# A change to a kernel

A Trainium2 kernel in Tile for eight cores. Each change is traced through the code before it is run; then its result is given, and at the end why.

## The inputs

From the reference program:

~~~python
kernel_name = 'mk_prb_d1_jaxref_r4_87a0d9'
~~~

The reference program's inputs, by name, type and shape, before any split over the cores:

~~~text
L0_attn_x: bfloat16 [2, 2048, 256]
L0_attn_Wq: bfloat16 [256, 256]
L0_attn_bq: bfloat16 [256]
L0_attn_Wk: bfloat16 [256, 256]
L0_attn_bk: bfloat16 [256]
L0_attn_Wv: bfloat16 [256, 256]
L0_attn_bv: bfloat16 [256]
L0_attn_Wo: bfloat16 [256, 256]
L0_attn_bo: bfloat16 [256]
L0_attn_relative_k: bfloat16 [511, 16]
L0_attn_relative_v: bfloat16 [511, 16]
L0_ffn_router_w: bfloat16 [8, 256]
L0_ffn_gate_w: bfloat16 [8, 256, 512]
L0_ffn_gate_b: bfloat16 [8, 512]
L0_ffn_up_w: bfloat16 [8, 256, 512]
L0_ffn_up_b: bfloat16 [8, 512]
L0_ffn_down_w: bfloat16 [8, 512, 256]
L0_ffn_down_b: bfloat16 [8, 256]
~~~

## The kernel

This version passes the check below. Parts that the changes do not touch are left out, as marked.

~~~python
import numpy as np
import concourse.bass as bass
from concourse import mybir
BF = mybir.dt.bfloat16
F32 = mybir.dt.float32
I32 = mybir.dt.int32
ALU = mybir.AluOpType
ACT = mybir.ActivationFunctionType
AX = mybir.AxisListType
ENG = mybir.EngineType
NB = 16
NCH = 8
UMIN = -796
TW = 1308
WMIN = -831
A1W = 768
NW1 = 448
NW2 = 708
EXT = 1535
E_PRO = 4
SUM_LO, SUM_HI = 1e-25, 1e25
def input_shard_spec():
    return {"L0_attn_x": ("core_a", None, None)}
def band_kind(c, rb):
    lo, hi = 256 * c, 256 * c + 255
    if rb * 128 - hi > 255:
        return 1
    if rb * 128 + 127 - lo < -766:
        return -1
    return 0
def consts():
    parts = []
    parts.append(np.eye(128))
    bc = np.zeros((128, 128))
# ... lines 35 to 48 stand in the diff
    for q in range(128):
        k, h2 = q % 32, (q // 32) % 2
        for kind in range(3):
# ... lines 52 to 57 stand in the diff
    parts.append(m8)
    parts.append(np.ones((128, 1)))
    return np.concatenate(parts, axis=1).astype(np.float32)
def kernel(tc, ins, outs):
    nc = tc.nc
    out = outs[0]
    x = ins["L0_attn_x"]
    q64 = (nc.sync.partition_id() % 4) * 64
    relk = ins["L0_attn_relative_k"]
    relv = ins["L0_attn_relative_v"]
    CT = nc.inline_tensor(consts(), name="consts_tab")
    per_cm = tc.sbuf_pool(name="per", bufs=1)
    per = per_cm.__enter__()
    work_cm = tc.sbuf_pool(name="work", bufs=2)
    work = work_cm.__enter__()
    dram_cm = tc.tile_pool(name="dram", bufs=1, space=bass.MemoryType.DRAM)
    dram = dram_cm.__enter__()
    w_cm = tc.sbuf_pool(name="wts", bufs=2)
    wpool = w_cm.__enter__()
    pro_cm = tc.sbuf_pool(name="pro", bufs=1)
    pro = pro_cm.__enter__()
    pp_cm = tc.psum_pool(name="pp", bufs=8)
    pp = pp_cm.__enter__()
    xo = per.tile([128, 4, 256], BF, name="xo")
# ... lines 82 to 88 stand in the diff
        wsb[nme] = pro.tile([128, 2, 256], BF, name="w_" + nme)
    xb = pro.tile([128, NB, 256], BF, name="xb")
    def load_w(nme):
        nc.sync.dma_start(out=wsb[nme][:], in_=ins["L0_attn_" + nme].rearrange("(o p) d -> p o d", p=128))
    load_w("Wq")
    nc.sync.dma_start(out=xb[:, 0:4], in_=x[0, 0:512].rearrange("(b p) d -> p b d", p=128))
    load_w("Wk")
    for i in range(1, 4):
        nc.sync.dma_start(out=xb[:, 4 * i:4 * i + 4], in_=x[0, 512 * i:512 * i + 512].rearrange("(b p) d -> p b d", p=128))
    load_w("Wv")
    rel8 = pro.tile([8, 2, 16], BF, name="rel8")
    rel2 = pro.tile([2, 16], BF, name="rel2")
    for a, t in ((0, 0), (1, 510)):
        nc.scalar.dma_start(out=rel8[:, a], in_=relk[t:t + 1].to_broadcast([8, 16]))
        nc.scalar.dma_start(out=rel2[a:a + 1], in_=relk[t:t + 1])
    bqp = pro.tile([8, 2, 16], BF, name="bqp")
# ... lines 105 to 110 stand in the diff
    nc.sync.dma_start(out=gub[:, 0], in_=ins["L0_ffn_gate_b"].rearrange("e (f p) -> (e f) p", p=128))
    nc.sync.dma_start(out=gub[:, 1], in_=ins["L0_ffn_up_b"].rearrange("e (f p) -> (e f) p", p=128))
    rk_sb = pro.tile([128, 4, 16], BF, name="rk_sb")
    nc.sync.dma_start(out=rk_sb[:, 0:3], in_=relk[0:384].rearrange("(t p) k -> p t k", p=128))
    nc.sync.dma_start(out=rk_sb[0:127, 3], in_=relk[384:511])
    bv3 = pro.tile([128, 256], BF, name="bv3")
    nc.sync.dma_start(out=bv3[:], in_=ins["L0_attn_bv"][:].unsqueeze(0).to_broadcast([128, 256]))
    rv2 = pro.tile([128, 2, 16], BF, name="rv2")
    for a, t in ((0, 0), (1, 510)):
        nc.sync.dma_start(out=rv2[:, a], in_=relv[t:t + 1].to_broadcast([128, 16]))
    experts = {}
    def load_expert(e):
        gw = wpool.tile([128, 2, 512], BF, name="gw")
        uw = wpool.tile([128, 2, 512], BF, name="uw")
        dw = wpool.tile([128, 4, 256], BF, name="dw")
        nc.sync.dma_start(out=gw[:], in_=ins["L0_ffn_gate_w"][e].rearrange("(k p) f -> p k f", p=128))
        nc.sync.dma_start(out=uw[:], in_=ins["L0_ffn_up_w"][e].rearrange("(k p) f -> p k f", p=128))
        nc.sync.dma_start(out=dw[:], in_=ins["L0_ffn_down_w"][e].rearrange("(k p) f -> p k f", p=128))
        experts[e] = (gw, uw, dw)
    load_expert(0)
    ext_v = dram.tile([EXT, 16], BF, name="ext_v")
    nc.sync.dma_start(out=ext_v[0:257], in_=relv[0:1].to_broadcast([257, 16]))
    nc.sync.dma_start(out=ext_v[257:768], in_=relv[:, :])
    nc.sync.dma_start(out=ext_v[768:1279], in_=relv[:, :])
    nc.sync.dma_start(out=ext_v[1279:1535], in_=relv[510:511].to_broadcast([256, 16]))
    load_expert(1)
    load_w("Wo")
    dbo = pro.tile([9, 256], BF, name="dbo")
    nc.sync.dma_start(out=dbo[0:8], in_=ins["L0_ffn_down_b"][:, :])
# ... lines 140 to 156 stand in the diff
        mv = pro.tile([128, n, 2], F32, name="mv%d" % n, bufs=3)
        for j in range(n):
            st = pro.tile([128, 6], F32, name="bnst", bufs=4)
            nc.vector.bn_stats(st[:], src[:, j])
            nc.vector.bn_aggr(mv[:, j], st[:])
        ve = pro.tile([128, n], F32, name="ve%d" % n, bufs=3)
        nc.vector.tensor_scalar_add(ve[:], mv[:, :, 1], 1e-5)
        rs = pro.tile([128, n], F32, name="rs%d" % n, bufs=3)
        nc.gpsimd.tensor_tensor(rs[:], ve[:], eps[:].to_broadcast([128, n]), op=ALU.pow)
        nm = pro.tile([128, n], F32, name="nm%d" % n, bufs=3)
        nc.vector.scalar_tensor_tensor(nm[:], mv[:, :, 0], -1.0, rs[:], ALU.mult, ALU.mult)
        return mv, rs, nm
    def psum(shape, dt=F32):
        return pp.tile(shape, dt, name="pp")
    mvo, rso, nmo = ln_stats(xo, 4)
    xn_o = pro.tile([128, 4, 256], BF, name="xn_o")
    for t in range(4):
        nc.vector.tensor_scalar(xn_o[:, t], xo[:, t], mvo[:, t, 0:1], rso[:, t:t + 1], ALU.subtract, ALU.mult)
    xnT = per.tile([128, 2, 512], BF, name="xnT")
    pt = psum([128, 2, 512], BF)
    for kt in range(2):
        for t in range(4):
            nc.tensor.transpose(pt[:, kt, 128 * t:128 * t + 128], xn_o[:, t, 128 * kt:128 * kt + 128], ident)
    nc.scalar.copy(xnT[:], pt[:])
    def wT(nme):
        pt = psum([128, 2, 256], BF)
        for o in range(2):
            for kt in range(2):
                nc.tensor.transpose(pt[:, kt, 128 * o:128 * o + 128], wsb[nme][:, o, 128 * kt:128 * kt + 128], ident)
        return pt
    rp = pro.tile([2, 8, 16], BF, name="rp")
    nc.vector.tensor_copy(rp[:], rel2[:].unsqueeze(1).to_broadcast([2, 8, 16]))
    bqd = pro.tile([8, 2, 2, 32], F32, name="bqd")
    nc.vector.memset(bqd[:], 0.0)
    bqr = pro.tile([8, 2, 2, 16], F32, name="bqr")
    nc.vector.tensor_tensor(bqr[:], bqp[:].unsqueeze(2).to_broadcast([8, 2, 2, 16]), rel8[:].unsqueeze(1).to_broadcast([8, 2, 2, 16]), op=ALU.mult)
    bqs = pro.tile([8, 2, 2], F32, name="bqs")
    nc.vector.reduce_sum(bqs[:], bqr[:], axis=AX.X)
    for a in range(2):
        nc.vector.tensor_copy(bqd[:, a, :, 0:16], bqp[:])
        nc.vector.tensor_copy(bqd[:, a, :, 16:20:2], bqs[:])
# ... lines 198 to 214 stand in the diff
    nc.vector.tensor_copy(rcol[:], ptb[:])
# ... lines 216 to 222 stand in the diff
    wvT = pro.tile([128, 2, 256], BF, name="wvT")
    nc.gpsimd.memset(wkP[:], 0.0)
    nc.gpsimd.memset(wqP[:], 0.0)
    pt = wT("Wq")
    v = pt[:].rearrange("p a (h k) -> p (a h) k", h=16)
    nc.vector.tensor_copy(wqP[:].rearrange("p a h k -> p (a h) k")[:, :, 0:16], v)
    nc.scalar.copy(wqR[:].rearrange("p a h r k -> p (a h) r k"), v.unsqueeze(2).to_broadcast([128, 32, 2, 16]))
    pr = psum([128, 2, 16, 2])
    for kt in range(2):
        for o in range(2):
            nc.tensor.matmul(pr[:, kt, 8 * o:8 * o + 8], wsb["Wq"][:, o, 128 * kt:128 * kt + 128], Rsel[:], start=True, stop=True)
    nc.vector.tensor_copy(wqP[:].rearrange("p a h k -> p (a h) k")[:, :, 16:20:2], pr[:].rearrange("p a h v -> p (a h) v"))
    pt = wT("Wk")
    nc.vector.tensor_copy(wkP[:].rearrange("p a h k -> p (a h) k")[:, :, 0:16], pt[:].rearrange("p a (h k) -> p (a h) k", h=16))
# ... lines 237 to 244 stand in the diff
            for hf in range(2):
                rhs = xnT[:, kt].rearrange("p (c f l) -> p c f l", c=8, f=2)[:, :, hf, :]
# ... lines 247 to 254 stand in the diff
        nc.tensor.transpose(pt[:, 128 * t:128 * t + n], rk_sb[0:n, t], ident[0:n, 0:n])
    extT = pro.tile([16, EXT + 1], BF, name="extT")
    nc.vector.tensor_copy(extT[:, 257:768], pt[:, 0:511])
    nc.vector.tensor_copy(extT[:, 768:1279], pt[:, 0:511])
    nc.vector.tensor_copy(extT[:, 0:257], pt[:, 0:1].to_broadcast([16, 257]))
    nc.vector.tensor_copy(extT[:, 1279:1536], pt[:, 510:511].to_broadcast([16, 257]))
    ext_k = dram.tile([16, EXT + 1], BF, name="ext_k")
    nc.sync.dma_start(out=ext_k[:], in_=extT[:])
    T = per.tile([128, TW], BF, name="T")
    for hf in range(2):
        for i in range(4):
            r0 = 64 * hf + 16 * i
            nc.sync.dma_start(out=T[r0:r0 + 16, :], in_=ext_k[:, bass.ds(227 - 32 * hf - i - q64, TW)])
    Kb = per.tile([128, 4, 2048], BF, name="Kb")
    Km = per.tile([128, 4, 2048], BF, name="Km")
    Vb = per.tile([128, NB, 288], BF, name="Vb")
    Vl = per.tile([128, 8, 288], BF, name="Vl")
    Vh = per.tile([128, 12, 288], BF, name="Vh")
    for vt in (Vb, Vh, Vl):
        nc.gpsimd.memset(vt[:, :, 16:272:17], 1.0)
        nc.gpsimd.memset(vt[:, :, 272:288], 1.0)
    bvl = bv3[:].rearrange("p (h k) -> p h k", h=16)
    rvb = [rv2[:, a].unsqueeze(1).to_broadcast([128, 16, 16]) for a in range(2)]
    def vview(vt, k):
        return vt[:, k, 0:272].rearrange("p (h k) -> p h k", h=16)[:, :, 0:16]
    for g4 in range(4):
        mv, rs, nm = ln_stats(xb[:, 4 * g4:4 * g4 + 4], 4)
        xn = pro.tile([128, 4, 256], BF, name="xn", bufs=2)
        for j in range(4):
            if j < 3:
                nc.scalar.activation(xn[:, j], xb[:, 4 * g4 + j], ACT.Identity, bias=nm[:, j:j + 1], scale=rs[:, j:j + 1])
            else:
                nc.gpsimd.tensor_scalar(xn[:, j], xb[:, 4 * g4 + j], mv[:, j, 0:1], rs[:, j:j + 1], ALU.subtract, ALU.mult)
        xbT = pro.tile([128, 2, 512], BF, name="xbT", bufs=2)
        pt = psum([128, 2, 512], BF)
        for kt in range(2):
            for j in range(4):
                nc.tensor.transpose(pt[:, kt, 128 * j:128 * j + 128], xn[:, j, 128 * kt:128 * kt + 128], ident)
        nc.vector.tensor_copy(xbT[:], pt[:])
        cs = slice(512 * g4, 512 * g4 + 512)
        for tt in range(4):
            pk = psum([128, 512])
            for kt in range(2):
                nc.tensor.matmul(pk[:], wkP[:, kt, 4 * tt:4 * tt + 4, :].rearrange("p h k -> p (h k)"), xbT[:, kt], start=kt == 0, stop=kt == 1)
            nc.scalar.activation(Kb[:, tt, cs], pk[:], ACT.Identity, bias=kbias[:, tt:tt + 1], scale=0.25)
        nc.sync.dma_start(out=Km[64:128, :, cs], in_=Kb[0:64, :, cs])
        nc.sync.dma_start(out=Km[0:64, :, cs], in_=Kb[64:128, :, cs])
        for j in range(4):
            rb = 4 * g4 + j
            pv = psum([128, 256])
            for kt in range(2):
                nc.tensor.matmul(pv[:], xbT[:, kt, 128 * j:128 * j + 128], wvT[:, kt], start=kt == 0, stop=kt == 1)
            nc.vector.tensor_tensor(vview(Vb, rb), pv[:].rearrange("p (h k) -> p h k", h=16), bvl, op=ALU.add)
            if rb >= 4:
                nc.gpsimd.tensor_tensor(vview(Vh, rb - 4), vview(Vb, rb), rvb[1], op=ALU.add)
    Qb = per.tile([128, 8, 8, 16, 4], BF, name="Qb")
    for h in range(16):
        pq = psum([128, 8, 8, 2])
        for kt in range(2):
            for hf in range(2):
                for j in range(2):
                    rhs = xnT[:, kt].rearrange("p (c f g j i) -> p c f g j i", c=8, f=2, g=8, j=2)[:, :, hf, :, j, :]
                    r0 = 64 * hf + 32 * j
                    nc.tensor.matmul(pq[r0:r0 + 32], wqR[:, kt, h].rearrange("p r k -> p (r k)"), rhs, start=kt == 0, stop=kt == 1)
        for j in range(2):
            nc.vector.scalar_tensor_tensor(
                Qb[:, :, :, h, 2 * j:2 * j + 2].rearrange("p c g i -> p (c g) i"), pq[:].rearrange("p c g i -> p (c g) i"), bias[:, 16 + h:17 + h],
                mq[:, 2 * j:2 * j + 2].unsqueeze(1).to_broadcast([128, 64, 2]), ALU.add, ALU.mult)
    pt = psum([128, 64], BF)
    for a in range(2):
        nc.tensor.transpose(pt[:, 32 * a:32 * a + 32], gub[:, a], ident[0:32, 0:32])
    gu = per.tile([128, 64], F32, name="gu")
    nc.vector.tensor_copy(gu[:], pt[:])
    gbh = per.tile([128, 32], F32, name="gbh")
    nc.vector.tensor_scalar_mul(gbh[:], gu[:, 0:32], 0.5)
    xnf = pro.tile([128, 4, 256], F32, name="xnf")
    for t in range(4):
        nc.gpsimd.tensor_scalar(xnf[:, t], xo[:, t], mvo[:, t, 0:1], rso[:, t:t + 1], ALU.subtract, ALU.mult)
    xnTf = pro.tile([128, 2, 512], F32, name="xnTf")
    for kt in range(2):
        pt = psum([128, 512])
        for t in range(4):
            nc.tensor.transpose(pt[:, 128 * t:128 * t + 128], xnf[:, t, 128 * kt:128 * kt + 128], identf)
        nc.scalar.copy(xnTf[:, kt], pt[:])
# ... lines 339 to 341 left out
    pt = psum([128, 2, 8])
    for kt in range(2):
        nc.tensor.transpose(pt[:, kt], rwf[:, 128 * kt:128 * kt + 128], identf[0:8, 0:8])
    nc.vector.tensor_copy(rwT[:], pt[:])
    pw = per.tile([128, 4, 8], F32, name="pw")
    lg = pro.tile([128, 4, 8], F32, name="lg")
    pt = psum([128, 4, 8])
    for t in range(4):
        for kt in range(2):
            nc.tensor.matmul(pt[:, t], xnTf[:, kt, 128 * t:128 * t + 128], rwT[:, kt], start=kt == 0, stop=kt == 1)
# ... lines 352 to 356 left out
    nc.vector.tensor_tensor(ex[:], lg[:], top[:, :, 0:1].to_broadcast([128, 4, 8]), op=ALU.subtract)
    nc.scalar.activation(ex[:], ex[:], ACT.Exp)
    mk = pro.tile([128, 4, 8], F32, name="mk")
    nc.vector.tensor_tensor(mk[:], lg[:], top[:, :, 1:2].to_broadcast([128, 4, 8]), op=ALU.is_ge)
    z = pro.tile([128, 4, 2], F32, name="z")
    nc.vector.reduce_sum(z[:, :, 0:1], ex[:], axis=AX.X)
    nc.vector.tensor_tensor(ex[:], ex[:], mk[:], op=ALU.mult)
    nc.vector.reduce_sum(z[:, :, 1:2], ex[:], axis=AX.X)
    den = pro.tile([128, 4, 1], F32, name="den")
    nc.vector.scalar_tensor_tensor(den[:], z[:, :, 0:1], 1e-9, z[:, :, 1:2], ALU.mult, ALU.add)
    nc.vector.reciprocal(den[:], den[:])
    pf = pro.tile([128, 4, 9], F32, name="pf")
    nc.vector.memset(pf[:], 1.0)
    nc.vector.tensor_tensor(pf[:, :, 0:8], ex[:], den[:].to_broadcast([128, 4, 8]), op=ALU.mult)
    nc.vector.tensor_scalar_mul(pw[:], pf[:, :, 0:8], 0.5)
    dbf = pro.tile([9, 256], F32, name="dbf")
    nc.vector.tensor_copy(dbf[:], dbo[:])
    y = per.tile([128, 4, 256], F32, name="y")
    pfT = pro.tile([9, 4, 128], F32, name="pfT")
    pt = psum([9, 4, 128])
    for t in range(4):
        nc.tensor.transpose(pt[:, t], pf[:, t], identf)
    nc.vector.tensor_copy(pfT[:], pt[:])
    for t in range(4):
        pt = psum([128, 256])
        nc.tensor.matmul(pt[:], pfT[:, t], dbf[:], start=True, stop=True)
        nc.vector.tensor_tensor(y[:, t], pt[:], xo[:, t], op=ALU.add)
    woc = pro.tile([128, 2, 16, 32], BF, name="woc")
    nc.gpsimd.memset(woc[:], 0.0)
    nc.gpsimd.tensor_copy(woc[:].rearrange("p o h k -> p (o h) k")[:, :, 0:16], wsb["Wo"][:].rearrange("p o (h k) -> p (o h) k", h=16))
    woP = per.tile([128, 4, 256], BF, name="woP")
    pt = psum([128, 4, 256], BF)
    for hb in range(4):
        for o in range(2):
# ... lines 391 to 429 stand in the diff
    evf = ext_v[:].rearrange("a k -> (a k)")
    def load_A(dst, w0, n):
        base = evf[bass.ds((192 + w0 - q64) * 16, n * 16)]
        src = bass.AP(base.tensor, base.offset, [[16, 128], [1, n * 16]], runtime_checks=base.runtime_checks, dep_tracking_offset=base.dep_tracking_offset)
        nc.sync.dma_start(out=dst, in_=src)
    A1 = per.tile([128, NW1 * 16], BF, name="A1")
    load_A(A1[:], A1W, NW1)
    pp_cm.__exit__(None, None, None)
    pro_cm.__exit__(None, None, None)
    late_cm = tc.sbuf_pool(name="late", bufs=1, reuse_waits="tile")
# ... lines 440 to 459 stand in the diff
            for hf in range(2):
                K = Kb if p % 2 == hf else Km
# ... lines 462 to 468 stand in the diff
                u = 128 * rb - 256 * c - 4 * g - UMIN
                for hf in range(2):
                    nc.tensor.matmul(
                        s[:, hf, :, 4 * g:4 * g + 4], T[64 * hf:64 * hf + 64, u:u + 128],
# ... lines 473 to 545 stand in the diff
        pc = misc([1, 1])
        nc.tensor.matmul(pc[:], ok[:, 1:2], onesf, start=True, stop=True)
        cnt = work.tile([1, 1], I32, name="cnt")
# ... lines 549 to 601 stand in the diff
            nc.vector.tensor_tensor(yo[:, t], y[:, t], yat[:, t], op=ALU.add)
        every = late.tile([128, 8, n * 256], BF, name="every%d" % n)
        with tc.collective(replica_groups=[list(range(8))], shared_outs=[every[:]], sems=1) as cc:
            (recv,) = cc.sems
            cc.remote_dma_broadcast_einops(every[:], yo[:, ts[0]:ts[0] + n].rearrange("p t d -> p (t d)"), remote_sem=recv, repeat="R p f -> S p R f")
            cc.wait_inc(recv, 16, acquire=[every[:]])
        ov = out[:, :, :].rearrange("b (t c q r) d -> b t c r q d", t=4, c=2, q=4)
        k = 0
        for i, t in enumerate(ts):
            for ch in range(2):
                for b in range(2):
# ... lines 613 to 648 stand in the diff
        cm.__exit__(None, None, None)
~~~

## The check

Each version is built for the chip and then run in the instruction-level simulator with its race detector on. The run must end, and the outputs must be finite and agree with the reference within bounds. A version can fail by a data race, a semaphore race, a deadlock, NaN or inf, wrong values, a read of memory that it has not written, or a refusal by the build. The simulator fills memory that was never written with NaN and refuses most reads of bytes that still belong to an earlier tile. Tile gives a tile its slot at its first write; tiles of one tag take their slots in the order in which the code first writes them, while other ready work may be reordered; a deadlock over slots is found when the kernel is built.

## Change 1, to the kernel above

~~~diff
--- before.py
+++ after.py
@@ -35,14 +35,14 @@
     for m in range(128):
         bc[32 * (m // 32) + 16, m] = 1.0
     parts.append(bc)
-    s = np.zeros((128, 4, 32))
+    s = np.zeros((128, 2, 32))
     for q in range(128):
-        s[q, q // 32, q % 16] = 1.0
-    parts.append(s.reshape(128, 128))
-    mr = np.zeros((128, 2))
+        s[q, q // 64, q % 16] = 1.0
+    parts.append(s.reshape(128, 64))
+    mr = np.zeros((128, 4))
     mq = np.zeros((128, 4))
     for q in range(128):
-        mr[q, 1 - (q % 32) // 16] = 1.0
+        mr[q, 3 - (q % 64) // 16] = 1.0
         mq[q, (q % 64) // 16] = 1.0
     parts += [mr, mq]
     mk = np.zeros((128, 3, 2))
@@ -52,6 +52,12 @@
             if k < 16 or (kind == 0 and k == 16) or (kind == 2 and k == 18):
                 mk[q, kind, h2] = 1.0
     parts.append(mk.reshape(128, 6))
+    m32 = np.zeros((128, 2))
+    for q in range(128):
+        for a in range(2):
+            if q % 32 < 16 or q % 32 == 16 + 2 * a:
+                m32[q, a] = 1.0
+    parts.append(m32)
     m8 = np.zeros((128, 8))
     for q in range(128):
         m8[q, q // 16] = 1.0
@@ -82,7 +88,7 @@
     for ch in range(2):
         src = x[0].rearrange("(t c r) d -> c r t d", t=4, c=2, r=256)[ch]
         nc.sync.dma_start(out=xo[64 * ch:64 * ch + 64], in_=src[bass.ds(q64, 64)])
-    cf = per.tile([128, 405], F32, name="cf")
+    cf = per.tile([128, 345], F32, name="cf")
     nc.scalar.dma_start(out=cf[:], in_=CT[:, :])
     wsb = {}
     for nme in ("Wq", "Wk", "Wv", "Wo"):
@@ -105,6 +111,8 @@
     nc.scalar.dma_start(out=bqp[:], in_=ins["L0_attn_bq"].rearrange("(t h k) -> t h k", t=8, h=2))
     bkk = pro.tile([4, 4, 16], BF, name="bkk")
     nc.scalar.dma_start(out=bkk[:], in_=ins["L0_attn_bk"].rearrange("(t h k) -> t h k", t=4, h=4))
+    bq44 = pro.tile([4, 4, 16], BF, name="bq44")
+    nc.scalar.dma_start(out=bq44[:], in_=ins["L0_attn_bq"].rearrange("(t h k) -> t h k", t=4, h=4))
     bq16 = pro.tile([16, 16], BF, name="bq16")
     nc.scalar.dma_start(out=bq16[:], in_=ins["L0_attn_bq"].rearrange("(h k) -> h k", h=16))
     gub = pro.tile([32, 2, 128], BF, name="gub")
@@ -140,17 +148,18 @@
     nc.sync.dma_start(out=dbo[8:9], in_=ins["L0_attn_bo"][:].unsqueeze(0))
     rw = pro.tile([8, 256], BF, name="rw")
     nc.sync.dma_start(out=rw[:], in_=ins["L0_ffn_router_w"][:, :])
-    cb = per.tile([128, 405], BF, name="cb")
+    cb = per.tile([128, 345], BF, name="cb")
     nc.vector.tensor_copy(cb[:], cf[:])
     identf = cf[:, 0:128]
     ident = cb[:, 0:128]
     bcb = cb[:, 128:256]
-    ssel = cb[:, 256:384].rearrange("p (j m) -> p j m", j=4)
-    mr = cb[:, 384:386]
-    mq = cb[:, 386:390]
-    mkf = cf[:, 390:396].rearrange("p (k h) -> p k h", k=3)
-    m8 = cf[:, 396:404]
-    onesf = cf[:, 404:405]
+    ssel = cb[:, 256:320].rearrange("p (j m) -> p j m", j=2)
+    mr = cb[:, 320:324]
+    mq = cb[:, 324:328]
+    mkf = cf[:, 328:334].rearrange("p (k h) -> p k h", k=3)
+    m32 = cf[:, 334:336]
+    m8 = cf[:, 336:344]
+    onesf = cf[:, 344:345]
     eps = per.tile([128, 1], F32, name="eps")
     nc.vector.memset(eps[:], -0.5)
     def ln_stats(src, n):
@@ -198,17 +207,25 @@
     bkd = pro.tile([4, 4, 32], F32, name="bkd")
     nc.vector.memset(bkd[:], 4.0)
     nc.vector.tensor_copy(bkd[:, :, 0:16], bkk[:])
+    bqf = pro.tile([4, 4, 32], F32, name="bqf")
+    nc.vector.memset(bqf[:], 0.0)
+    nc.vector.tensor_copy(bqf[:, :, 0:16], bq44[:])
+    bqr4 = pro.tile([4, 4, 2, 16], F32, name="bqr4")
+    nc.vector.tensor_tensor(bqr4[:], bq44[:].unsqueeze(2).to_broadcast([4, 4, 2, 16]), rel8[0:4].unsqueeze(1).to_broadcast([4, 4, 2, 16]), op=ALU.mult)
+    bqs4 = pro.tile([4, 4, 2], F32, name="bqs4")
+    nc.vector.reduce_sum(bqs4[:], bqr4[:], axis=AX.X)
+    nc.vector.tensor_copy(bqf[:, :, 16:20:2], bqs4[:])
     bq4 = pro.tile([16, 8, 16], F32, name="bq4")
     nc.vector.tensor_copy(bq4[:], bq16[:].unsqueeze(1).to_broadcast([16, 8, 16]))
     ptf = psum([128, 32])
     nc.tensor.transpose(ptf[:, 0:8], bqd[:].rearrange("t a h k -> t (a h k)"), identf[0:8, 0:8])
     nc.tensor.transpose(ptf[:, 8:12], bkd[:].rearrange("t h k -> t (h k)"), identf[0:4, 0:4])
+    nc.tensor.transpose(ptf[:, 12:16], bqf[:].rearrange("t h k -> t (h k)"), identf[0:4, 0:4])
     nc.tensor.transpose(ptf[:, 16:32], bq4[:].rearrange("h r k -> h (r k)"), identf[0:16, 0:16])
     ptb = psum([128, 2], BF)
     nc.tensor.transpose(ptb[:], rp[:].rearrange("t h k -> t (h k)"), ident[0:2, 0:2])
     bias = per.tile([128, 32], F32, name="bias")
-    nc.vector.tensor_copy(bias[:, 0:12], ptf[:, 0:12])
-    nc.vector.tensor_copy(bias[:, 16:32], ptf[:, 16:32])
+    nc.vector.tensor_copy(bias[:], ptf[:])
     kbias = per.tile([128, 4], F32, name="kbias")
     nc.vector.tensor_scalar_mul(kbias[:], bias[:, 8:12], 0.25)
     rcol = pro.tile([128, 2], F32, name="rcol")
@@ -216,7 +233,7 @@
     Rsel = pro.tile([128, 8, 2], BF, name="Rsel")
     nc.vector.tensor_tensor(Rsel[:], m8.unsqueeze(2).to_broadcast([128, 8, 2]), rcol[:].unsqueeze(1).to_broadcast([128, 8, 2]), op=ALU.mult)
     bm = pro.tile([128, 6, 8], F32, name="bm")
-    nc.vector.tensor_tensor(bm[:], bias[:, 0:8].unsqueeze(1).to_broadcast([128, 6, 8]), cf[:, 390:396].unsqueeze(2).to_broadcast([128, 6, 8]), op=ALU.mult)
+    nc.vector.tensor_tensor(bm[:], bias[:, 0:8].unsqueeze(1).to_broadcast([128, 6, 8]), cf[:, 328:334].unsqueeze(2).to_broadcast([128, 6, 8]), op=ALU.mult)
     wqP = pro.tile([128, 2, 16, 32], BF, name="wqP")
     wkP = pro.tile([128, 2, 16, 32], BF, name="wkP")
     wqR = pro.tile([128, 2, 16, 2, 16], BF, name="wqR")
@@ -237,8 +254,8 @@
     pt = wT("Wv")
     nc.scalar.copy(wvT[:], pt[:])
     Qk = per.tile([128, 8, 8, 2, 32], BF, name="Qk")
-    Ql = per.tile([128, 8, 4, 2, 32], BF, name="Ql")
-    Qh = per.tile([128, 8, 6, 2, 32], BF, name="Qh")
+    Qm = per.tile([128, 8, 8, 2, 32], BF, name="Qm")
+    Qf = per.tile([128, 2, 4, 512], BF, name="Qf")
     for p in range(8):
         pq = psum([128, 8, 32])
         for kt in range(2):
@@ -247,8 +264,14 @@
                 nc.tensor.matmul(pq[64 * hf:64 * hf + 64], wqP[:, kt, 2 * p:2 * p + 2].rearrange("p h k -> p (h k)"), rhs, start=kt == 0, stop=kt == 1)
         for h2 in range(2):
             nc.vector.tensor_scalar(Qk[:, p, :, h2, :], pq[:], bias[:, p:p + 1], mkf[:, 1, h2:h2 + 1], ALU.add, ALU.mult)
-            nc.scalar.activation(Qh[:, p, :, h2, :], pq[:, 0:6], ACT.Identity, bias=bm[:, 4 + h2, p:p + 1], scale=mkf[:, 2, h2:h2 + 1])
-            nc.scalar.activation(Ql[:, p, :, h2, :], pq[:, 4:8], ACT.Identity, bias=bm[:, h2, p:p + 1], scale=mkf[:, 0, h2:h2 + 1])
+            nc.scalar.activation(Qm[:, p, 0:8:2, h2, :], pq[:, 0:8:2], ACT.Identity, bias=bm[:, 4 + h2, p:p + 1], scale=mkf[:, 2, h2:h2 + 1])
+            nc.scalar.activation(Qm[:, p, 1:8:2, h2, :], pq[:, 1:8:2], ACT.Identity, bias=bm[:, h2, p:p + 1], scale=mkf[:, 0, h2:h2 + 1])
+    for hb in range(4):
+        pq = psum([128, 512])
+        for kt in range(2):
+            nc.tensor.matmul(pq[:], wqP[:, kt, 4 * hb:4 * hb + 4].rearrange("p h k -> p (h k)"), xnT[:, kt], start=kt == 0, stop=kt == 1)
+        for a in range(2):
+            nc.vector.tensor_scalar(Qf[:, a, hb], pq[:], bias[:, 12 + hb:13 + hb], m32[:, a:a + 1], ALU.add, ALU.mult)
     pt = psum([16, 512], BF)
     for t in range(4):
         n = 128 if t < 3 else 127
@@ -391,39 +414,39 @@
             nc.tensor.transpose(pt[:, hb, 128 * o:128 * o + 128], woc[:, o, 4 * hb:4 * hb + 4, :].rearrange("p h k -> p (h k)"), ident)
     nc.vector.tensor_copy(woP[:], pt[:])
     hts = {}
-    def ffn_up(e, f, pm):
+    def ffn_up(e, f, pm, t0, n):
         gw, uw, _ = experts[e]
-        if f == 0:
+        if f == 0 and t0 == 0:
             hts[e] = work.tile([128, 4, 512], BF, name="hT", bufs=1)
         hT = hts[e]
-        pg = pm([128, 512])
-        for kt in range(2):
-            nc.tensor.matmul(pg[:], gw[:, kt, 128 * f:128 * f + 128], xnT[:, kt], start=kt == 0, stop=kt == 1)
-        pu = pm([128, 512])
-        for kt in range(2):
-            nc.tensor.matmul(pu[:], uw[:, kt, 128 * f:128 * f + 128], xnT[:, kt], start=kt == 0, stop=kt == 1)
+        pgu = [pm([128, 512]), pm([128, 512])] if n == 512 else [pm([128, 2, 256])] * 2
+        pg, pu = (pgu[0][:], pgu[1][:]) if n == 512 else (pgu[0][:, 0], pgu[0][:, 1])
+        for w, po in ((gw, pg), (uw, pu)):
+            for kt in range(2):
+                nc.tensor.matmul(po, w[:, kt, 128 * f:128 * f + 128], xnT[:, kt, t0:t0 + n], start=kt == 0, stop=kt == 1)
+        j = 4 * e + f
         th = work.tile([128, 512], BF, name="th")
-        j = 4 * e + f
-        nc.scalar.activation(th[:], pg[:], ACT.Tanh, bias=gbh[:, j:j + 1], scale=0.5)
-        t1 = work.tile([128, 512], BF, name="t1")
-        nc.gpsimd.tensor_scalar_add(t1[:], th[:], 1.0)
+        nc.scalar.activation(th[:, 0:n], pg, ACT.Tanh, bias=gbh[:, j:j + 1], scale=0.5)
+        ub = work.tile([128, 512], BF, name="ub")
+        nc.vector.tensor_scalar_add(ub[:, 0:n], pu, gu[:, 32 + j:33 + j])
         a1 = work.tile([128, 512], BF, name="a1")
-        nc.vector.scalar_tensor_tensor(a1[:], pg[:], gu[:, j:j + 1], t1[:], ALU.add, ALU.mult)
-        nc.vector.scalar_tensor_tensor(hT[:, f], pu[:], gu[:, 32 + j:33 + j], a1[:], ALU.add, ALU.mult)
+        nc.vector.scalar_tensor_tensor(a1[:, 0:n], pg, gu[:, j:j + 1], ub[:, 0:n], ALU.add, ALU.mult)
+        nc.vector.scalar_tensor_tensor(hT[:, f, t0:t0 + n], th[:, 0:n], 1.0, a1[:, 0:n], ALU.add, ALU.mult)
     def ffn_down(e, tp, pm):
         dw = experts[e][2]
         hT = hts[e]
-        for t in (2 * tp, 2 * tp + 1):
-            pd = pm([128, 256])
+        pd = pm([128, 2, 256])
+        for i in range(2):
+            t = 2 * tp + i
             for f in range(4):
-                nc.tensor.matmul(pd[:], hT[:, f, 128 * t:128 * t + 128], dw[:, f], start=f == 0, stop=f == 3)
-            nc.vector.scalar_tensor_tensor(y[:, t], pd[:], pw[:, t, e:e + 1], y[:, t], ALU.mult, ALU.add)
-    def ffn_quanta(e, pm):
-        return [lambda f=f: ffn_up(e, f, pm) for f in range(4)] + [lambda tp=tp: ffn_down(e, tp, pm) for tp in range(2)]
+                nc.tensor.matmul(pd[:, i], hT[:, f, 128 * t:128 * t + 128], dw[:, f], start=f == 0, stop=f == 3)
+            nc.vector.scalar_tensor_tensor(y[:, t], pd[:, i], pw[:, t, e:e + 1], y[:, t], ALU.mult, ALU.add)
+    def ffn_quanta(e, pm, n):
+        return [lambda f=f, t0=t0: ffn_up(e, f, pm, t0, n) for t0 in range(0, 512, n) for f in range(4)] + [lambda tp=tp: ffn_down(e, tp, pm) for tp in range(2)]
     for e in range(E_PRO):
         if e >= 2:
             load_expert(e)
-        for qn in ffn_quanta(e, psum):
+        for qn in ffn_quanta(e, psum, 512):
             qn()
     for rb in range(8):
         nc.gpsimd.tensor_tensor(vview(Vl, rb), vview(Vb, rb), rvb[0], op=ALU.add)
@@ -440,20 +463,24 @@
     late = late_cm.__enter__()
     ps_s_cm = tc.psum_pool(name="ps_s", bufs=2)
     ps_s = ps_s_cm.__enter__()
-    ps_v_cm = tc.psum_pool(name="ps_v", bufs=2)
+    ps_v_cm = tc.psum_pool(name="ps_v", bufs=1)
     ps_v = ps_v_cm.__enter__()
-    ps_m_cm = tc.psum_pool(name="ps_m", bufs=2)
+    ps_m_cm = tc.psum_pool(name="ps_m", bufs=1)
     ps_m = ps_m_cm.__enter__()
     A2 = late.tile([128, NW2 * 16], BF, name="A2")
     load_A(A2[:], 0, NW2)
     yat = late.tile([128, 4, 256], F32, name="yat")
     yo = late.tile([128, 4, 256], BF, name="yo")
-    rng = late.tile([128, NCH, 2], F32, name="rng")
+    rng = late.tile([128, 4, 2], F32, name="rng")
     def misc(shape, dt=F32):
         return ps_m.tile(shape, dt, name="m")
-    def scores(c, rb):
+    def far(cc, rb):
+        ks = [band_kind(2 * cc + a, rb) for a in range(2)]
+        return ks[0] if ks[0] == ks[1] else 0
+    def scores_band(c, rb):
         kind = band_kind(c, rb)
-        Q, c0 = ((Ql, c - 4), (Qk, c), (Qh, c))[kind + 1]
+        assert kind == 0 or (kind == 1) == (c % 2 == 0)
+        Q = Qm if kind else Qk
         s = ps_s.tile([128, 2, 16, 32], F32, name="s")
         sf = s[:].rearrange("p f h l -> p f (h l)")
         for p in range(8):
@@ -462,7 +489,7 @@
                 nc.tensor.matmul(
                     sf[:, hf, 64 * p:64 * p + 64],
                     K[64 * hf:64 * hf + 64, p // 2, 128 * rb:128 * rb + 128],
-                    Q[64 * hf:64 * hf + 64, p, c0].rearrange("p a b -> p (a b)"),
+                    Q[64 * hf:64 * hf + 64, p, c].rearrange("p a b -> p (a b)"),
                     start=p == 0, stop=p == 7 and kind != 0, skip_group_check=True)
         if kind == 0:
             for g in range(8):
@@ -473,73 +500,146 @@
                         Qb[64 * hf:64 * hf + 64, c, g].rearrange("p h i -> p (h i)"),
                         start=False, stop=g == 7, skip_group_check=True)
         return s
-    def soft(s, name="P", bufs=8):
-        P = late.tile([128, 2, 16, 32], BF, name=name, bufs=bufs)
-        nc.scalar.activation(P[:].rearrange("p f h l -> p (f h l)"), s[:].rearrange("p f h l -> p (f h l)"), ACT.Exp)
+    def scores_far(cc, rb, jp):
+        a = 0 if far(cc, rb) < 0 else 1
+        s = ps_s.tile([128, 2, 4, 128], F32, name="s")
+        for hb in range(4):
+            for j2 in range(2):
+                r0 = 32 * (2 * jp + j2)
+                nc.tensor.matmul(s[:, j2, hb], Kb[r0:r0 + 32, hb, 128 * rb:128 * rb + 128], Qf[r0:r0 + 32, a, hb, 128 * cc:128 * cc + 128],
+                                 start=hb == 0, stop=hb == 3, skip_group_check=True, tile_position=(r0, 0))
+        return s
+    def flat(ap):
+        return ap.rearrange("p a b c -> p (a b c)")
+    def step_scores(cc, rb, use):
+        for i in range(2):
+            use(i, scores_far(cc, rb, i) if far(cc, rb) else scores_band(2 * cc + i, rb))
+    def step_exp(cc, rb, name="P", bufs=4):
+        P = late.tile([128, 2, 1024], BF, name=name, bufs=bufs)
+        step_scores(cc, rb, lambda i, s: nc.scalar.activation(P[:, i], flat(s[:]), ACT.Exp))
         return P
-    def pv_unit(c, rb, P, avr):
-        kind = band_kind(c, rb)
-        V, k0 = ((Vl, rb), (Vb, rb), (Vh, rb - 4))[kind + 1]
+    def alloc_acc():
+        return ps_v.tile([128, 512], F32, name="av"), [ps_v.tile([128, 512], F32, name="ar%d" % i) for i in range(2)]
+    bands = [[rb for rb in range(NB) if band_kind(c, rb) == 0] for c in range(NCH)]
+    def step_pv(cc, rb, P, acc):
+        av, ar = acc
+        f = far(cc, rb)
         for h in range(16):
             ct, hb = h % 4, h // 4
-            nc.tensor.matmul(avr[32 * ct:32 * ct + 32, 64 * hb:64 * hb + 64], V[:, k0, 17 * h:17 * h + 32], P[:, :, h, :],
-                             start=rb == 0 and hb == 0, stop=False, skip_group_check=True)
-        if kind == 0:
-            for m in range(8):
-                for j in range(4):
-                    l0 = 16 * j + 2 * m
-                    w = 128 * rb - 256 * c - l0 - 1 - WMIN
-                    At, w = (A1, w - A1W) if w >= A1W else (A2, w)
-                    nc.tensor.matmul(avr[32 * j:32 * j + 32, 256 + 32 * m:256 + 32 * m + 32], At[:, 16 * w:16 * w + 32],
-                                     P[:, j // 2, :, l0 % 32:l0 % 32 + 2],
-                                     start=False, stop=False, skip_group_check=True)
-    ats = {}
-    def fin1(c, avr):
-        o2 = work.tile([128, 8, 16, 2], BF, name="o2")
-        nc.vector.tensor_tensor(o2[:].rearrange("p m h i -> p (m h) i"), avr[:, 256:512].rearrange("p (a i) -> p a i", i=2), mr.unsqueeze(1).to_broadcast([128, 128, 2]), op=ALU.mult)
-        return o2
-    def fin2(c, avr, o2):
-        for hb in range(4):
+            if f:
+                V, k0 = (Vl, rb) if f < 0 else (Vh, rb - 4)
+                runs = [(V, k0, P[:].rearrange("p i n -> p (i n)")[:, 512 * ct + 128 * hb:512 * ct + 128 * hb + 128], 0, 128)]
+            else:
+                ks = [band_kind(2 * cc + i, rb) for i in range(2)]
+                Pv = P[:].rearrange("p i (f h l) -> p i f h l", f=2, h=16)
+                if ks[0] == ks[1]:
+                    runs = [(Vb, rb, Pv.rearrange("p i f h l -> p (i f) h l")[:, :, h, :], 0, 128)]
+                else:
+                    runs = []
+                    for i in range(2):
+                        V, k0 = ((Vl, rb), (Vb, rb), (Vh, rb - 4))[ks[i] + 1]
+                        runs.append((V, k0, Pv[:, i, :, h, :], 64 * i, 64))
+            for V, k0, rhs, o, n in runs:
+                nc.tensor.matmul(av[32 * ct:32 * ct + 32, 128 * hb + o:128 * hb + o + n], V[:, k0, 17 * h:17 * h + 32], rhs,
+                                 start=rb == 0 and hb == 0 and o == 0, stop=False, skip_group_check=True)
+        for i in range(2):
+            c = 2 * cc + i
+            if band_kind(c, rb) == 0:
+                Pv = P[:, i].rearrange("p (f h l) -> p f h l", f=2, h=16)
+                for g in range(8):
+                    for hf in range(2):
+                        w = 128 * rb - 256 * c - 32 * hf - 4 * g - 3 - WMIN
+                        At, w = (A1, w - A1W) if w >= A1W else (A2, w)
+                        nc.tensor.matmul(ar[i][64 * hf:64 * hf + 64, 64 * g:64 * g + 64], At[:, 16 * w:16 * w + 64], Pv[:, hf, :, 4 * g:4 * g + 4],
+                                         start=rb == bands[c][0] and g == 0, stop=rb == bands[c][-1], skip_group_check=True)
+    def finish_steps(cc, acc):
+        av, ar = acc
+        st = {}
+        o2 = work.tile([128, 2, 8, 16, 4], BF, name="o2", bufs=1)
+        for i in range(2):
+            nc.vector.tensor_tensor(o2[:, i].rearrange("p g h i -> p (g h) i"), ar[i][:].rearrange("p (a i) -> p a i", i=4), mr.unsqueeze(1).to_broadcast([128, 128, 4]), op=ALU.mult)
+        def fin2():
+            for hb in range(4):
+                for hf in range(2):
+                    for ct in range(4):
+                        h = 4 * hb + ct
+                        for i in range(2):
+                            o = 128 * hb + 64 * i + 32 * hf
+                            nc.tensor.matmul(av[32 * ct:32 * ct + 32, o:o + 32], ssel[:, hf], o2[:, i, :, h, :], start=False, stop=True, skip_group_check=True)
+            hi = work.tile([128, 512], BF, name="hi", bufs=1)
+            nc.vector.tensor_copy(hi[:], av[:])
+            lo = work.tile([128, 512], BF, name="lo", bufs=1)
+            nc.vector.tensor_tensor(lo[:], av[:], hi[:], op=ALU.subtract)
+            st["hl"] = hi, lo
+        def fin3():
+            pb = misc([128, 512])
+            nc.tensor.matmul(pb[:], bcb, st["hl"][0][:], start=True, stop=False)
+            nc.tensor.matmul(pb[:], bcb, st["hl"][1][:], start=False, stop=True)
+            rc = work.tile([128, 512], F32, name="rc", bufs=1)
+            nc.vector.reciprocal(rc[:], pb[:])
+            st["at"] = work.tile([128, 4, 128], BF, name="at", bufs=1)
+            nc.vector.tensor_tensor(st["at"][:].rearrange("p b l -> p (b l)"), av[:], rc[:], op=ALU.mult)
+            nc.vector.reduce_max(rng[:, cc, 0:1], rc[:], axis=AX.X)
+            nc.vector.tensor_reduce(rng[:, cc, 1:2], rc[:], axis=AX.X, op=ALU.min)
+        def fin4():
+            py = misc([128, 256])
+            for hb in range(4):
+                nc.tensor.matmul(py[:], st["at"][:, hb], woP[:, hb], start=hb == 0, stop=hb == 3)
+            nc.vector.tensor_copy(yat[:, cc], py[:])
+        return [fin2, fin3, fin4]
+    mrow = dram.tile([NCH, 1024], BF, name="mrow")
+    def redo(cc):
+        mx = late.tile([128, 2, 2, 16, 32], BF, name="mx")
+        for rb in range(NB):
+            def upd(i, s):
+                if far(cc, rb):
+                    for j2 in range(2):
+                        for k in range(2):
+                            for hf in range(2):
+                                d = mx[:, k, hf, 2 * i + j2:16:4, :]
+                                v = s[:, j2, :, 64 * k + 32 * hf:64 * k + 32 * hf + 32]
+                                if rb == 0:
+                                    nc.vector.tensor_copy(d, v)
+                                else:
+                                    nc.vector.tensor_tensor(d, v, d, op=ALU.max)
+                else:
+                    d, v = flat(mx[:, i]), flat(s[:])
+                    if rb == 0:
+                        nc.vector.tensor_copy(d, v)
+                    else:
+                        nc.vector.tensor_tensor(d, v, d, op=ALU.max)
+            step_scores(cc, rb, upd)
+        for k in range(2):
+            c = 2 * cc + k
+            m8t = work.tile([128, 8], F32, name="m8t", bufs=1)
+            pt = misc([128, 1024], BF)
+            mf = flat(mx[:, k])
+            for b in range(8):
+                nc.tensor.transpose(pt[:, 128 * b:128 * b + 128], mf[:, 128 * b:128 * b + 128], ident)
+            nc.vector.reduce_max(m8t[:], pt[:].rearrange("p (k r) -> p k r", k=8), axis=AX.X)
+            mn = work.tile([128, 8], BF, name="mn", bufs=1)
+            nc.vector.tensor_scalar_mul(mn[:], m8t[:], -1.0)
+            nc.sync.dma_start(out=mrow[c].rearrange("(b p) -> p b", p=128), in_=mn[:])
+            src = mrow[c:c + 1].rearrange("o (f p a l) -> o f p a l", f=2, p=8, a=2)
+            for hf in range(2):
+                for h2 in range(2):
+                    r = 32 * (2 * hf + h2) + 17
+                    for Q in (Qk, Qm):
+                        nc.sync.dma_start(out=Q[r:r + 1, :, c, h2, :], in_=src[:, hf, :, h2, :])
+            srcf = mrow[c:c + 1].rearrange("o (f b j l) -> o f b j l", f=2, b=4, j=4)
             for j in range(4):
-                for ct in range(4):
-                    h = 4 * hb + ct
-                    nc.tensor.matmul(avr[32 * ct:32 * ct + 32, 64 * hb + 16 * j:64 * hb + 16 * j + 16], ssel[:, j], o2[:, :, h, :],
-                                     start=False, stop=True, skip_group_check=True)
-        hi = work.tile([128, 256], BF, name="hi")
-        nc.vector.tensor_copy(hi[:], avr[:, 0:256])
-        lo = work.tile([128, 256], BF, name="lo")
-        nc.vector.tensor_tensor(lo[:], avr[:, 0:256], hi[:], op=ALU.subtract)
-        return hi, lo
-    def fin3(c, avr, hl, tag):
-        pb = misc([128, 256])
-        nc.tensor.matmul(pb[:], bcb, hl[0][:], start=True, stop=False)
-        nc.tensor.matmul(pb[:], bcb, hl[1][:], start=False, stop=True)
-        rc = work.tile([128, 256], F32, name="rc")
-        nc.vector.reciprocal(rc[:], pb[:])
-        if c % 2 == 0:
-            ats[c // 2] = work.tile([128, 4, 2, 64], BF, name="at" + tag)
-        nc.vector.tensor_tensor(ats[c // 2][:, :, c % 2], avr[:, 0:256].rearrange("p (b l) -> p b l", b=4), rc[:].rearrange("p (b l) -> p b l", b=4), op=ALU.mult)
-        nc.vector.reduce_max(rng[:, c, 0:1], rc[:], axis=AX.X)
-        nc.vector.tensor_reduce(rng[:, c, 1:2], rc[:], axis=AX.X, op=ALU.min)
-    def fin4(c):
-        t = c // 2
-        py = misc([128, 256])
-        for hb in range(4):
-            nc.tensor.matmul(py[:], ats[t][:, hb].rearrange("p c l -> p (c l)"), woP[:, hb], start=hb == 0, stop=hb == 3)
-        nc.vector.tensor_copy(yat[:, t], py[:])
-    def finish_steps(c, avr, tag=""):
-        st = {}
-        steps = [lambda: st.update(hl=fin2(c, avr, st["o2"])), lambda: fin3(c, avr, st["hl"], tag)]
-        if c % 2 == 1:
-            steps.append(lambda: fin4(c))
-        st["o2"] = fin1(c, avr)
-        return steps
-    mrow = dram.tile([NCH, 1024], BF, name="mrow")
-    def guard(cs):
-        n = len(cs)
+                for hf in range(2):
+                    for a in range(2):
+                        nc.sync.dma_start(out=Qf[32 * j + 17:32 * j + 18, a, :, 64 * c + 32 * hf:64 * c + 32 * hf + 32], in_=srcf[:, hf, :, j, :])
+        acc = alloc_acc()
+        for rb in range(NB):
+            step_pv(cc, rb, step_exp(cc, rb, "Pg", 1), acc)
+        for stp in finish_steps(cc, acc):
+            stp()
+    def guard(ccs):
         mm = work.tile([128, 2], F32, name="mm")
-        nc.vector.reduce_max(mm[:, 0:1], rng[:, cs[0]:cs[-1] + 1, 0], axis=AX.X)
-        nc.vector.tensor_reduce(mm[:, 1:2], rng[:, cs[0]:cs[-1] + 1, 1], axis=AX.X, op=ALU.min)
+        nc.vector.reduce_max(mm[:, 0:1], rng[:, ccs[0]:ccs[-1] + 1, 0], axis=AX.X)
+        nc.vector.tensor_reduce(mm[:, 1:2], rng[:, ccs[0]:ccs[-1] + 1, 1], axis=AX.X, op=ALU.min)
         ok = work.tile([128, 2], F32, name="ok")
         nc.vector.tensor_scalar(ok[:, 0:1], mm[:, 0:1], 1.0 / SUM_LO, None, ALU.is_le)
         nc.vector.scalar_tensor_tensor(ok[:, 1:2], mm[:, 1:2], 1.0 / SUM_HI, ok[:, 0:1], ALU.is_ge, ALU.mult)
@@ -549,53 +649,8 @@
         nc.vector.tensor_copy(cnt[:], pc[:])
         rv = nc.values_load(cnt[0:1, 0:1], min_val=0, max_val=128)
         with tc.If(rv < 128):
-            for c in cs:
-                mx = late.tile([128, 1024], F32, name="mx")
-                for rb in range(NB):
-                    s = scores(c, rb)
-                    sv = s[:].rearrange("p f h l -> p (f h l)")
-                    if rb == 0:
-                        nc.vector.tensor_copy(mx[:], sv)
-                    else:
-                        nc.vector.tensor_tensor(mx[:], sv, mx[:], op=ALU.max)
-                m8t = work.tile([128, 8], F32, name="m8t")
-                for half in range(2):
-                    pt = misc([128, 512])
-                    for k in range(4):
-                        nc.tensor.transpose(pt[:, 128 * k:128 * k + 128], mx[:, 512 * half + 128 * k:512 * half + 128 * k + 128], identf)
-                    nc.vector.reduce_max(m8t[:, 4 * half:4 * half + 4], pt[:].rearrange("p (k r) -> p k r", k=4), axis=AX.X)
-                mn = work.tile([128, 8], BF, name="mn")
-                nc.vector.tensor_scalar_mul(mn[:], m8t[:], -1.0)
-                nc.sync.dma_start(out=mrow[c].rearrange("(b p) -> p b", p=128), in_=mn[:])
-                for hf in range(2):
-                    for h2 in range(2):
-                        r = 32 * (2 * hf + h2) + 17
-                        src = mrow[c:c + 1].rearrange("o (f p a l) -> o f p a l", f=2, p=8, a=2)[:, hf, :, h2, :]
-                        for kind, (Q, c0) in enumerate(((Ql, c - 4), (Qk, c), (Qh, c))):
-                            if any(band_kind(c, rb) == kind - 1 for rb in range(NB)):
-                                nc.sync.dma_start(out=Q[r:r + 1, :, c0, h2, :], in_=src)
-                avr = ps_v.tile([128, 512], F32, name="avr")
-                for rb in range(NB):
-                    pv_unit(c, rb, soft(scores(c, rb), "Pg", 1), avr)
-                for stp in finish_steps(c, avr, "g"):
-                    stp()
-    units = [(c, rb) for c in range(NCH) for rb in range(NB)]
-    fillers = []
-    for e in range(E_PRO, 8):
-        fillers += [lambda e=e: load_expert(e)] + ffn_quanta(e, misc)
-    todo = []
-    Ps = {}
-    avrs = {}
-    def fill():
-        if todo:
-            todo.pop(0)()
-        if fillers:
-            f = fillers.pop(0)
-            f()
-            if f.__defaults__ and len(f.__defaults__) == 1 and len(fillers) % 7 == 6:
-                fillers.pop(0)()
-    evs = []
-    every_b = [None]
+            for cc in ccs:
+                redo(cc)
     def combine_and_send(ts):
         n = len(ts)
         for t in ts:
@@ -613,36 +668,41 @@
                     eng = (nc.sync, nc.scalar)[k % 2] if n == 1 else nc.sync
                     k += 1
                     eng.dma_start(out=ov[b, t, ch], in_=every[64 * ch:64 * ch + 64, 4 * b:4 * b + 4, 256 * i:256 * i + 256])
-    def S(k):
-        if k < 128:
-            Ps[k] = soft(scores(*units[k]))
+    fillers = []
+    for e in range(E_PRO, 8):
+        qs = ffn_quanta(e, misc, 256)
+        fillers += [lambda e=e, q0=qs[0]: (load_expert(e), q0())] + qs[1:]
+    todo = []
+    pvq = []
+    accs = {}
     man_cm = tc.manual_schedule(engines={ENG.PE, ENG.Activation})
     man_cm.__enter__()
-    S(0)
-    S(1)
-    for g in range(32):
-        S(4 * g + 2)
-        S(4 * g + 3)
-        fill()
-        S(4 * g + 4)
-        S(4 * g + 5)
-        for k in range(4 * g, 4 * g + 4):
-            c, rb = units[k]
+    def drain_pv(keep, most):
+        while len(pvq) > keep and most > 0 and not (todo and len(todo) > 1):
+            cc, rb, P = pvq.pop(0)
             if rb == 0:
-                avrs[c] = ps_v.tile([128, 512], F32, name="avr")
-            pv_unit(c, rb, Ps.pop(k), avrs[c])
-        if g % 4 == 3:
-            todo += finish_steps(g // 4, avrs[g // 4])
-        if g == 27:
+                accs[cc] = alloc_acc()
+            step_pv(cc, rb, P, accs[cc])
+            most -= 1
+            if rb == NB - 1:
+                todo.extend(finish_steps(cc, accs[cc]))
+    for k in range(64):
+        cc, rb = k // NB, k % NB
+        pvq.append((cc, rb, step_exp(cc, rb)))
+        if todo:
+            todo.pop(0)()
+        drain_pv(1, 2)
+        if fillers:
+            fillers.pop(0)()
+        if k == 53:
             while fillers:
                 fillers.pop(0)()
-            while todo:
-                todo.pop(0)()
-            guard([0, 1, 2, 3, 4, 5])
+            guard([0, 1, 2])
             combine_and_send([0, 1, 2])
+    drain_pv(0, 9)
     while todo:
         todo.pop(0)()
-    guard([6, 7])
+    guard([3])
     combine_and_send([3])
     man_cm.__exit__(None, None, None)
     for cm in (ps_m_cm, ps_v_cm, ps_s_cm, late_cm, w_cm, dram_cm, work_cm, per_cm):
~~~

### Trace

1. Hunks in order.
 - Constants: `s` becomes [128,2,32], `mr` four columns, `m32` added; `cf`/`cb` go from 405 to 345 columns and are re-sliced.
 - Biases: `bq44`, `bqf`, `bqr4`, `bqs4` added; `ptf[:, 12:16]` filled and `bias` copied whole.
 - Queries: `Ql`/`Qh` become `Qm` (even chunks kind 1, odd kind -1); `Qf` added.
 - FFN: `ffn_up` takes `t0, n`; for n=256, gate and up share one PSUM tile; `ffn_down` shares one tile.
 - PSUM pools: `ps_v` and `ps_m` go from bufs=2 to bufs=1.
 - Attention: chunk pairs `cc`, `scores_far`, tags `av`, `ar0`, `ar1`; `P` has 4 slots.
 - Redo and guard: `redo(cc)` per pair, calling `alloc_acc()` inside `tc.If`.
 - Driver: 64 steps, `pvq`, `drain_pv`, guards at k == 53 and at the end.

2. Constants. Widths are 128+128+64+4+4+6+2+8+1 = 345. Slices 256:320, 320:324, 324:328, 328:334, 334:336, 336:344, 344:345 match the append order, and `bm` reads 328:334. They agree.

3. Is every column of `ptf` written before `bias` copies all 32? Columns 0:8, 8:12, 12:16 and 16:32 come from four transposes, the third being the new `bqf`. `bqf` is memset, then columns 0:16 and 16,18 are filled. Closed by the new transpose line.

4. Kinds. With d = 128rb - 256c, kind is 1 for d ≥ 512, -1 for d ≤ -896, else 0. Kind 1 occurs for c 0..5 and kind -1 for c 4..7. Mixed pairs: cc=0 at rb 4,5 (c=0 kind 1); cc=2 at rb 2,3 (c=5 kind -1) and rb 12,13 (c=4 kind 1); cc=3 at rb 6,7 (c=7 kind -1). The assert in `scores_band` holds, and `Qm` was built with `bm[:, 4 + h2]` for even and `bm[:, h2]` for odd chunks. Correct.

5. Do the four-row `At` windows run over? w = d + 828 - 32hf - 4g. For d=-768: 0..60. For d=-128: 640..700, ending at 704 ≤ 708. For d=0: 768 maps to A1 row 0. For d=384: 1212-768=444, and 16*444+64 = 7168 = 448*16. Row w+3-i serves query i, matching `mr[q, 3 - (q % 64) // 16]`. In bounds.

6. Far scores. `s[:, j2, hb]` puts j2 in its own 2 KiB bank, so row tiles 32*(2jp) and 32*(2jp+1) write different banks. The Trainium skill's TensorE page and PSUM page make this matter: two row tiles of one tiling mode that write one bank and quadrant collide when nothing orders them. The ACT read separates the next use of a slot. `start=hb == 0` clears the bank, and later hb overwrite clear bits. P offset 512*ct+128*hb equals jp*1024+j2*512+hb*128. Consistent.

7. Accumulator bits. In `av`, the first matmul per quadrant ct has rb=0, hb=0, o=0 and `start`; hb 1..3 at rb=0 find clear bits. In `ar[i]`, `start` at g=0 of the first band block covers both 64-partition halves. `fin2` adds `ssel[:, hf]` products at 128*hb+64*i+32*hf, the same column order as far blocks. Values look right.

8. Shared FFN bank. For n=256, `pg`'s group is finished before `pu`'s `start` clears bits, and bits only are cleared, so `pg` data stays. In `ffn_down`, DVE reads of `pd[:, 0]` against PE writes of `pd[:, 1]` are a same-bank pair, which Tile orders. New operands: each DVE instruction has one PSUM tensor input (`av` minus `hi`, `pg` with `ub`). Legal.

9. PSUM: `ps_s` 2 x 2 banks, `ps_v` 3 x 1, `ps_m` 1, total 8 banks. It fits, with no spare. SBUF: Q storage grows by 6144 B, `Pg` by 2048 and `o2` by 1024, while `at` shrinks by 3072. The printed tiles of the passing version already total about 213,900 B against a usable 212,992 B, so the printed lines cannot form the limit.

10. Do four `P` slots suffice in the loop? At k=16 the drain runs pv 15 and `todo` gets 3 steps. At k=17 `fin2` is popped, two remain, and `not (todo and len(todo) > 1)` blocks the drain: pvq = [16,17]. At k=18, `fin3` is popped, pvq = [16,17,18], and two are drained. At most three are held. `alloc_acc` for cc=1 comes at k=18, after `fin3`, the last reader of the old `av`. In the main loop a single accumulator slot works.

11. Does it also work at the guard? Running the end of cc=2: at k=48 pv 47 drains and `todo` has 3. At k=49 `fin2`. At k=50 `fin3`, then `drain_pv(1, 2)` pops 48 and 49; 48 has rb=0, so `accs[cc] = alloc_acc()` for cc=3, and `step_pv` writes `av` at once (far, kind -1). The sole `av` slot is now cc=3's. At k=51 `fin4`, pv 50; k=52, pv 51; k=53, pv 52. Then `guard([0, 1, 2])` is called.

12. Inside the guard, `redo(cc)` runs `acc = alloc_acc()` and `step_pv(cc, rb, ..., acc)`, whose first matmul writes a new `av` tile with tag "av". `ps_v` has bufs=1. The slot frees only when all accesses of cc=3's `av` are done: pv 53..63, `fin2` and `fin3`, all issued after the guard in the code. PE and Activation are inside `tc.manual_schedule`, so PE keeps code order, and the `If` is scheduled as one unit. The redo matmul waits for cc=3's release, while cc=3's remaining matmuls stand behind it on PE.

13. Was anything closing that earlier? The removed code had `ps_v` bufs=2: at g == 27 chunk 6 held one `avr` slot and the redo took the other. The new line `ps_v_cm = tc.psum_pool(name="ps_v", bufs=1)` removes that second slot. Whether the branch is taken at run time is irrelevant, since slots are assigned when the kernel is built. The `ar` tags do not interlock here: cc=3's first band block is rb=6, not yet written at k=53. `av` alone makes the cycle.

14. Remaining places. The final `guard([3])` comes after all `todo` is drained, so it has free slots. In `redo`, `mx` in BF matches the `pt` BF transpose of 2 KiB; `Pg` has its own tag; `misc` is free at the guard.

15. Weighing: layouts, indices and banks hold. The slot cycle on `av` at k=53 lies on every schedule, and no printed line breaks it; the SBUF total stays a lesser uncertainty. The build should find a deadlock: the redo's `av` waits for cc=3's `av`, whose last uses come after the redo.

Verdict before the run: it deadlocks (chance of passing: 6 in 100).

### Result

The version was refused by the build.

~~~text
ValueError: Not enough space for pool "late" with 68.15625 kb per partition, max_allocated=0 in MemoryType.SB. There was 65.03125 kb per partition left
Pool allocated at kernel.py:523
~~~

## Trying a fix

Pool "late" asks 68.15625 kb = 69,792 B: A2 22,656, yat 4,096, yo 2,048, rng 32, four P 16,384, mx 4,096, Pg 4,096, every3 12,288, every1 4,096. Only 65.03125 kb = 66,592 B remain beneath it: 3,200 B short. Pg doubled from 2,048 to 4,096 B, and the new Qf (8,192 B) in "per" lowers the remainder. A repair must save 3,200 B; mx is dead after its transposes, before the first Pg, and has equal size, so sharing Pg's slot saves 4,096 without shrinking the pipeline. Behind this lies the cycle of steps 11 to 13: with ps_v bufs=1, step 48 takes av before the guard at k == 53. The guard belongs at k == 49, with todo emptied, before the drain at k=50.

~~~diff
--- before.py
+++ after.py
@@ -590,5 +590,5 @@
     mrow = dram.tile([NCH, 1024], BF, name="mrow")
     def redo(cc):
-        mx = late.tile([128, 2, 2, 16, 32], BF, name="mx")
+        mx = late.tile([128, 2, 2, 16, 32], BF, name="Pg", bufs=1)
         for rb in range(NB):
             def upd(i, s):
@@ -695,7 +695,9 @@
         if fillers:
             fillers.pop(0)()
-        if k == 53:
+        if k == 49:
             while fillers:
                 fillers.pop(0)()
+            while todo:
+                todo.pop(0)()
             guard([0, 1, 2])
             combine_and_send([0, 1, 2])
~~~

The pool falls to 65,696 B, 896 B under the limit. mx and Pg alternate in code order, and each is last read before the next is written. At k=49 pvq holds 48 and 49, todo holds fin3 and fin4; emptying todo releases av before the redo, and cc=3 allocates only at k=50, with three P slots held. PSUM still takes exactly eight banks. The remaining risk is a hidden fault in the rewritten far scores or redo, never run so far. Chance of passing: 80 in 100.

The patched version passed the check.

The run confirms that the version builds and passes; it was not run on a chip. It does not prove the `av` cycle, since the pool repair was never run without the moved guard. The patch cures the pool fault. `Qf`'s 8,192 B are gross: with `Qm` replacing `Ql` and `Qh`, query storage grows by 6,144 B. Given up are four steps of cc=3 ahead of the guard, the spacing of `fin3` and `fin4`, and separate slots for `mx` and `Pg`. The final guard already follows an emptied `todo`.

## Why change 1 failed

The rule that decides the case: a pool must fit in what the open pools beneath it leave, and it takes, summed over its tags, the tag's slots times its largest tile.

Two growths meet. Outside `late`, about 3,680 B: query storage adds 6,144 and `o2` 1,024, while one `at` slot in place of four returns 3,072, and `cf`, `cb` and small tiles return the rest. Inside it, 2,016 B: `Pg` adds 2,048 and `rng` returns 32. The old `mx` was no smaller, since BF halves the bytes and the pair doubles the elements. What protected these lines before was only the room still free, less than the two growths together.

On a chip. The build refuses this version, so no program exists and nothing reaches a chip.

The trace in hindsight. Step 9 went wrong: "The printed tiles of the passing version already total about 213,900 B against a usable 212,992 B, so the printed lines cannot form the limit." A total above the limit for a kernel that passes meant a miscount, and the sum was dropped. Recounted with 32-byte padding, the printed `per`, `work`, `wts` and `late` tiles give about 210,340 B before the change and 216,030 B after, against the 208 KiB that the Trainium skill's SBUF page calls usable. Step 9's own listed changes net +6,144 B, more than the 2,496 B free before, which is the whole growth of 5,696 B less the 3,200 B that the message shows missing. Step 14 passed over "`Pg` has its own tag", the very separate slot that the repair merges.

Step 15 inherits the error when it calls the SBUF total "a lesser uncertainty". Step 4's list of mixed pairs leaves out cc=1 at rb 8 and 9 (c=2 kind 1); its conclusion holds, since c=2 is even.

Steps 10 to 12, the `av` cycle at k == 53, recount correctly but were not run; the build stopped at the pool first. Step 13 misreads the old code: at g == 27 the steps of chunk 6 were added to `todo` and `while todo:` ran them before the guard, so chunk 6 no longer held an `avr` slot. That draining kept the cycle from forming before, not the second slot. The patched version does not have the cycle: at k == 49 it empties `todo` and runs the guard before cc=3 has allocated its accumulators.

To carry over. When a change adds resident tiles or widens slots in a nearly full SBUF, sum every pool open at the same time, tag by tag with its `bufs`. If the sum says that the passing kernel does not fit, recount it rather than abandon it.
